# A change to a kernel

A Trainium2 kernel in raw Bass. Each change is traced through the code before it is run; then its result is given, and at the end why.

## The inputs

The reference program's inputs, by name, type and shape:

~~~text
x: float32 [16, 128, 256]
ctx_1024: float32 [16, 128, 256]
g_xattn: float32 [1]
g_ffn: float32 [1]
L0_xattn_ln_g: float32 [256]
L0_xattn_ln_b: float32 [256]
L0_xattn_cln_g: float32 [256]
L0_xattn_cln_b: float32 [256]
L0_xattn_Wq: float32 [256, 1024]
L0_xattn_Wkv: float32 [256, 128]
L0_xattn_Wo: float32 [1024, 256]
L0_xattn_Wff1: float32 [256, 2048]
L0_xattn_Wff2: float32 [1024, 256]
L0_ffn_gate_w: float32 [8, 256]
L0_ffn_up_w: float32 [8, 256, 256]
L0_ffn_up_b: float32 [8, 256]
L0_ffn_down_w: float32 [8, 256, 256]
L0_ffn_down_b: float32 [8, 256]
L0_ffn_sh_up_w: float32 [256, 256]
L0_ffn_sh_up_b: float32 [256]
L0_ffn_sh_down_w: float32 [256, 256]
L0_ffn_sh_down_b: float32 [256]
~~~

## The kernel

This version passes the check below. Parts that the changes do not touch are left out, as marked.

~~~python
from contextlib import ExitStack
import numpy as np
import concourse.bass as bass
from concourse import mybir
F32 = mybir.dt.float32
F32R = mybir.dt.float32r
I32 = mybir.dt.int32
ALU = mybir.AluOpType
ACT = mybir.ActivationFunctionType
AX = mybir.AxisListType
P = 128
NB, D = 16, 256
H, DH = 16, 64
FF = 1024
NE, HID = 8, 256
KT = D // P
NG = NB // 2
GT = 2 * P
NU = 8
# ... lines 20 to 31 left out
def mix_index(name, g, first, last):
    if g is None:
        return MIX_PRO.index(name)
    if first:
        return len(MIX_PRO) + MIX_FIRST.index(name)
    base = len(MIX_PRO) + len(MIX_FIRST) - len(MIX_MID)
    return g * len(MIX_MID) + (base + (MIX_LAST if last else MIX_MID).index(name))
def ln_base(call):
    return call * LN_STEPS
def mix_bank(name, g, first, last):
    if g is None or first:
# ... lines 43 to 51 stand in the diff
PARK_FROM = 2
PARK_STEPS = (2, 4, 5, 7)
STEPS = 4
ST = 4 * P
TPS = ST // P
# ... lines 57 to 76 left out
def program(nc, x, ctx_in, g_xattn, g_ffn, ln_g, ln_b, cln_g, cln_b, Wq, Wkv, Wo, Wff1, Wff2,
            gate_w, up_w, up_b, down_w, down_b, sh_up_w, sh_up_b, sh_down_w, sh_down_b, out):
    stack = ExitStack()
    with stack:
        def sb(name, shape, dt=F32):
            return stack.enter_context(nc.sbuf_tensor(name, shape, dt))
        def sem(name):
            return stack.enter_context(nc.semaphore(name))
# ... lines 85 to 87 left out
        wkv = [sb("wkv_h", [P, KT, P], F32R), sb("wkv_l", [P, KT, P], F32R)]
# ... lines 89 to 94 left out
        gw_t = gate_t[:, 0:4 * NE].rearrange("p (a k e) -> p a k e", a=2, k=KT)
        gw = [[gate_t[:, (KT * a + k) * NE:(KT * a + k) * NE + P] for k in range(KT)] for a in range(2)]
        ones, before = gate_t[:, 4 * NE:4 * NE + P], gate_t[:, 4 * NE + P:4 * NE + 2 * P]
        chosen = gate_t[:, 4 * NE + 2 * P:4 * NE + 2 * P + 3 * NE]
        stage = sb("stage", [P, 2, 1024])
        ident = sb("ident", [P, P])
        NROW = 5 + NE
        cols = sb("cols", [P, KT, NROW])
# ... lines 103 to 111 left out
        cnT, xnT, uT = [[acts[:, 512 * i:512 * (i + 1)].rearrange("p (k n) -> p k n", k=2) for i in (n, n + 1)]
# ... lines 113 to 126 left out
        th = sb("th", [P, GT])
        kvT = th
        u1 = sb("u1", [P, GT])
        uf = sb("uf", [P, GT])
# ... lines 131 to 137 left out
        spare = sb("spare", [P, 4 * ROW + 8])
# ... lines 139 to 208 left out
        hh = q_t.rearrange("p a m n -> p (a m n)").rearrange("p (s a m n) -> p s a m n", s=2, a=2, m=KT)
        hf = norm_probs.rearrange("p s (m n) -> p s m n", m=KT)
# ... lines 211 to 214 left out
        bank = [stack.enter_context(nc.psum_tensor(f"bank{i}", [P, 512], F32)) for i in range(8)]
        sc_ps, t_ps, pv_ps, out_ps, mix_ps = bank[0:2], bank[2], bank[3], bank[4], bank[5:8]
# ... lines 217 to 226 left out
        kv_hi_done = sem("kv_hi_done")
        chunk_hi_done = sem("chunk_hi_done")
        chunk_split_done = [sem(f"chunk_split_done{n}") for n in range(NCA)]
        ring_hi_done = sem("ring_hi_done")
        ring_ready = sem("ring_ready")
# ... lines 232 to 240 left out
        gw_done = sem("gw_done")
        gates_done = sem("gates_done")
        mix_filled = sem("mix_filled")
        mix_freed = sem("mix_freed")
# ... lines 245 to 249 left out
        cnT_ready = sem("cnT_ready")
# ... lines 251 to 267 left out
        tanh_done = sem("tanh_done")
        u1_done = sem("u1_done")
        uh_done = sem("uh_done")
        u_ready = sem("u_ready")
        ff2_done = sem("ff2_done")
# ... lines 273 to 297 left out
        gathered = [sem(f"gathered{i}") for i in range(4)]
        gT_filled = sem("gT_filled")
# ... lines 300 to 309 left out
        y_added = [sem(f"y_added{i}") for i in range(4)]
        up_filled = sem("up_filled")
# ... lines 312 to 318 stand in the diff
        written = sem("written")
        stored = sem("stored")
        block = stack.enter_context(nc.Block())
        def buffer(n):
            if n < NCA:
                i = n % NSTAGE
                return (stage[:, i, :] if i < 2 else spare[:, 0:1024] if i == 2 else slow_stage), i
# ... lines 326 to 332 left out
        def runs(t):
            return 0 <= t < TILES
# ... lines 335 to 347 left out
        def chunk_loads(n):
            s, _ = buffer(n)
            if n >= NCA:
                c = n - NCA
                s = s.rearrange("p (m k n) -> p m k n", m=2, k=KT)
                pair = (sh_up_w, sh_down_w) if c == 0 else (up_w[c - 1], down_w[c - 1])
# ... lines 354 to 360 left out
            if name.startswith("ff1"):
                src = Wff1.rearrange("(k p) (h n) -> p k h n", p=P, h=2)[:, :, :, 256 * i:256 * i + 256]
                dst = s.rearrange("p (k h n) -> p k h n", k=KT, h=2)
                return [(dst[:, k], src[:, k]) for k in range(KT)]
            w = Wff2 if name.startswith("ff2") else Wo
            return [(s.rearrange("p (k n) -> p k n", k=4), w.rearrange("(k p) n -> p k n", p=P)[:, 4 * i:4 * i + 4, :])]
        def stage_value(n):
            parks = 32 * (NG - 2) if n >= NCA and buffer(n)[1] == 0 else 0
# ... lines 369 to 376 stand in the diff
            return rows[2 + TPS * j:2 + TPS * j + TPS].rearrange("b p d -> p b d")
        def halves(bank_ap, two):
            return bank_ap[:, :].rearrange("p (a n) -> p a n", a=two)
        @block.sync
        def _(sp):
            def load_x(g):
                sp.dma_start(xs[:, 2 * g:2 * g + 2, :], x[2 * g:2 * g + 2].rearrange("b p d -> p b d")
                             ).then_inc(x_in[g], 16)
            def load_ctx(g):
                if g > 0:
                    sp.wait_ge(cnorm_done, g)
                sp.dma_start(ct[:, :, :], ctx_in[2 * g:2 * g + 2].rearrange("b p d -> p b d")
                             ).then_inc(ctx_loaded, 16)
            def load_chunk(n):
                buf = buffer(n)[1]
                before = [m for m in range(n) if buffer(m)[1] == buf]
                if before:
                    split(sp, before[-1])
                for dst, src in chunk_loads(n):
# ... lines 396 to 406 stand in the diff
            load_ctx(2)
            load_chunk(NCA)
            split(sp, 8)
            split(sp, 9)
            for g in range(1, NG - 1):
                if g > 1:
                    sp.wait_ge(park_stored, 32 * (g - 1))
# ... lines 414 to 419 left out
                sp.wait_ge(park_lo, 4 * g)
                for i, part in enumerate(park_parts):
                    sp.dma_start(parked[e - PARK_FROM, :, i::2, :],
                                 part.bitcast(F32).rearrange("p (m k) n -> p m (k n)", m=2)).then_inc(park_stored, 16)
            sp.wait_ge(park_stored, 32 * (NG - 2))
            for c in (1, 2):
                load_chunk(NCA + c)
            sp.wait_ge(pad_done, 3)
            sp.wait_ge(starts_done, 1)
# ... lines 429 to 445 left out
            sp.wait_ge(wo_done, NG * NU)
            sp.wait_ge(bias_stored, 16)
            sp.wait_ge(down_sums_stored, 16)
# ... lines 449 to 454 left out
            def load_tile(t):
                unit = units.pop(t)
                sp.dma_start(rows_g[:, t % 4, :], by_tile[bass.ds(unit, 1)].rearrange("a p n -> p (a n)")
                             ).then_inc(gathered[t % 4], 16)
            by_tile = slot_rows.rearrange("(a p) n -> a p n", p=P)
            sp.wait_ge(dn_freed, USE_DOWN[0] + 2)
            sp.dma_start(tiles_of(out, 0), xs[:, 0:TPS, :]).then_inc(written, 16)
            sp.wait_ge(tables_done, 1)
            units = {t: tile_unit(t) for t in range(4)}
            sp.wait_ge(routed, 64 * (NG + 1))
            for t in range(TILES):
# ... lines 466 to 471 stand in the diff
        def _(pool):
            pool.memset(ident[:, :], 0.0).then_inc(ident_done, 1)
# ... lines 474 to 484 left out
            pool.iota(token_step, [[0, 2]], base=GT, channel_multiplier=0)
            pool.memset(before.bitcast(F32), 1.0).then_inc(sort_consts, 1)
            pool.wait_ge(sort_consts, 1)
            pool.affine_select(out=before, in_=before.bitcast(F32), compare_op=ALU.is_gt, fill=0.0,
# ... lines 489 to 499 stand in the diff
                                   ).then_inc(ready, 1)
            def expert_lo(c):
                src, dst = expert_split(c)
                pool.wait_ge(ring_hi_done, c + 1)
                for m in range(2):
                    for k in range(KT):
                        done = pool.tensor_tensor(dst[:, 2 * m + 1, k], src[:, m, k], dst[:, 2 * m, k].bitcast(F32),
                                                  ALU.subtract)
                done.then_inc(ring_ready, 1)
# ... lines 509 to 511 left out
            def iteration(g, first=False, last=False):
                for s in range(NU):
                    u = g * NU + s
                    pool.wait_ge(rden_done, u + 1)
                    pool.tensor_tensor(pr[:, s % 2], pr[:, s % 2],
                                       rden[:, s % 2, :].unsqueeze(2).broadcast_to((P, 4, P)),
                                       ALU.mult).then_inc(probs_ready, 1)
# ... lines 519 to 524 stand in the diff
                        pool.wait_ge(token_done, g + 1)
# ... lines 526 to 528 left out
                    if s == 5 and not first:
                        pool.wait_ge(routed, g * 64)
                        pool.tensor_tensor(tokens, tokens, token_step.unsqueeze(2).broadcast_to((P, 2, NE)), ALU.add
# ... lines 532 to 534 left out
                    if s in PARK_STEPS and not first and not last:
                        k = PARK_STEPS.index(s)
                        pool.wait_ge(park_hi, g * 4 + (k - 3))
                        pool.tensor_tensor(park_parts[1][:, k], park_src[:, k], park_parts[0][:, k].bitcast(F32),
                                           ALU.subtract).then_inc(park_lo, 1)
# ... lines 540 to 559 left out
                    if s == 4 and last:
                        pool.wait_ge(pad_done, 3)
                        for i in range(4):
                            r = slice(32 * i, 32 * i + 32)
# ... lines 564 to 570 stand in the diff
                    transposed_lo(xnT, g * 2 + 4, xnT_ready)
# ... lines 572 to 575 left out
            split_lo(2)
# ... lines 577 to 583 stand in the diff
            iteration(NG - 1, last=True)
# ... lines 585 to 593 left out
                send(xrow_last, k)
# ... lines 595 to 605 stand in the diff
            pool.wait_ge(stored, 16 * (TPS - 1))
            for t in range(TILES):
# ... lines 608 to 623 left out
                pool.indirect_dma_start(out_rows, bass.IndirectOffsetOnAxis(ap=meta[:, t, 0:1].bitcast(I32), axis=0),
                                        ys[:, at:at + D], None, compute_op=ALU.add).then_inc(y_added[t % 4], 16)
# ... lines 626 to 628 left out
        def _(act):
# ... lines 630 to 638 left out
            def keys_hi(g, first, last):
# ... lines 640 to 643 left out
                act.activation(kvT[:, :], b[:, 0:GT], ACT.Copy).then_inc(kvT_done, 1)
# ... lines 645 to 648 left out
            def values_hi(g, first, last):
                b = mix_ps[mix_bank("V", g, first, last)]
                act.wait_ge(mix_filled, mix_index("V", g, first, last) + 1)
                if g is not None:
                    act.wait_ge(pv_filled, g * NU + NU)
                act.activation(vv[0][:, :, DH:2 * DH], turned_values(b), ACT.Copy).then_inc(vh_done, 1)
            def queries_hi(pair, g, first, last):
                b = mix_ps[mix_bank(f"QP{pair}", g, first, last)]
                act.wait_ge(mix_filled, mix_index(f"QP{pair}", g, first, last) + 1)
                act.activation(q[0][:, 2 * pair:2 * pair + 2, :], halves(b, 2), ACT.Copy).then_inc(qh_done, 1)
            def attended_hi(u, very_first):
# ... lines 660 to 662 left out
                act.activation(oT[0][:, :, :], attended, ACT.Copy).then_inc(oh_done, 1)
            def probs_hi(u, very_first):
                act.wait_ge(pT_filled, u + 1)
# ... lines 666 to 679 stand in the diff
                        attended_hi(u - 2, first and s == 2)
                    if s < NU:
# ... lines 682 to 686 left out
                        for h in range(4):
# ... lines 688 to 706 stand in the diff
                        act.activation(park_parts[0][:, k], park_src[:, k], ACT.Copy).then_inc(park_hi, 1)
# ... lines 708 to 711 left out
                    if s == 5 and not first:
                        act.wait_ge(x1norm_done, g)
                        act.wait_ge(routed, g * 64)
                        act.activation(xrow[:, :, 0:D], xn[:, 0:2, :], ACT.Copy).then_inc(row_copied, 1)
# ... lines 716 to 719 left out
                    if s == 4 and not first:
                        act.wait_ge(mix_filled, mix_index("X1T", g, first, last) + 1)
# ... lines 722 to 731 left out
            def x1_hi(g, b):
                act.activation(xmT[0][:, :, bass.ds(g * GT, GT)], halves(b, KT), ACT.Copy).then_inc(xmh_done, 1)
# ... lines 734 to 736 left out
            def expert_hi(c):
                src, dst = expert_split(c)
                landed(act, NCA + c)
                act.activation(dst[:, 0::2], src, ACT.Copy).then_inc(ring_hi_done, 1)
            def split_hi(n):
                src, hi, _ = chunk_split(n)
                landed(act, n)
                act.activation(hi, src, ACT.Copy).then_inc(chunk_hi_done, 1)
            split_hi(1)
            split_hi(2)
            act.wait_ge(gates_loaded, 32)
# ... lines 748 to 760 stand in the diff
                iteration(g)
            iteration(NG - 1, last=True)
            def hidden_hi(step):
                def activate(m):
                    act.wait_ge(up_filled, step * KT + m + 1)
                    if step >= 2:
                        act.wait_ge(h_ready, (step - 2) * KT + m + 1)
                    act.activation(hf[:, step % 2, m, :], up_ps[2 * (step % 2) + m][:, :], ACT.Silu, bias=cols[:, m, 4:5]
                                   ).then_inc(silu_done, 1)
                def high_part(m):
                    act.wait_ge(silu_done, step * KT + m + 1)
                    if m == 0 and step >= 2:
                        act.wait_ge(dn_filled, USE_DOWN[step - 2] + 1)
                    act.activation(hh[:, step % 2, 0, m, :], hf[:, step % 2, m, :], ACT.Copy).then_inc(hh_done, 1)
# ... lines 775 to 790 left out
            def tile_step(t, c):
# ... lines 792 to 798 left out
                if runs(t - 3):
# ... lines 800 to 803 left out
                    act.activation(ys[:, (n % RING) * D:(n % RING) * D + D], y_biased[(c + 1) % 2], ACT.Copy,
                                   scale=meta[:, n, 1:2]).then_inc(y_copied, 1)
# ... lines 806 to 810 left out
        def _(dve):
# ... lines 812 to 875 left out
            def keys_lo(g, first, last, gn):
# ... lines 877 to 886 left out
                done.then_inc(mix_freed, 1)
                if g is not None and not first:
                    dve.wait_ge(mix_freed, mix_index("K", g, first, last) + 1)
            def values_lo(g, first, last, gn):
                b = mix_ps[mix_bank("V", g, first, last)]
                dve.wait_ge(vh_done, gn + 1)
                dve.tensor_tensor(vv[1][:, :, DH:2 * DH], turned_values(b), vv[0][:, :, DH:2 * DH].bitcast(F32),
                                  ALU.subtract).then_inc(mix_freed, 1)
            def queries_lo(pair, g, first, last, gn):
                b = mix_ps[mix_bank(f"QP{pair}", g, first, last)]
# ... lines 897 to 906 stand in the diff
            dve.wait_ge(zeros_done, 1)
# ... lines 908 to 913 left out
            dve.wait_ge(cols_filled, 1)
# ... lines 915 to 945 stand in the diff
                                  ).then_inc(o_ready, 1)
            def x1_lo(g, b):
                at = bass.ds(g * GT, GT)
                dve.wait_ge(xmh_done, g + 1)
                return dve.tensor_tensor(xmT[1][:, :, at], halves(b, KT), xmT[0][:, :, at].bitcast(F32), ALU.subtract)
            def iteration(g, first=False, last=False):
                call = g + 1
                lo, hi = 4 if last else 0, 4 if first else 6
                at_step = 0
                def small_steps(count):
                    nonlocal at_step
                    for at_step in range(at_step, at_step + count):
# ... lines 958 to 963 stand in the diff
                        dve.wait_ge(scores_filled, u + 1)
                        if not (first and s < 2):
# ... lines 966 to 971 stand in the diff
                        if not last:
                            dve.wait_ge(ctx_loaded, g * 16 + 32)
                        small_steps(2)
# ... lines 975 to 995 left out
                    if s == 6 and not first:
                        take_logits(g - 1, mix_ps[mix_bank("GL", g, first, last)]).then_inc(mix_freed, 1)
                        dve.wait_ge(mix_freed, mix_index("GL", g, first, last) + 1)
# ... lines 999 to 1005 left out
                    if s < NU:
                        dve.wait_ge(exp_done, u + 1)
# ... lines 1008 to 1013 stand in the diff
                        dve.wait_ge(pTh_done, u)
                        dve.tensor_tensor(pT[1][:, :], t_ps[:, :], pT[0][:, :].bitcast(F32), ALU.subtract
                                          ).then_inc(pT_ready, 1)
                    if s == 5 and not first:
                        dve.wait_ge(mix_filled, mix_index("GL", g, first, last) + 1)
# ... lines 1019 to 1038 stand in the diff
                        choose(g - 1)
                        choice_total(g - 1)
# ... lines 1041 to 1092 left out
            def hot_choices(n):
                dve.wait_ge(route_step, n * ROUTE_STEPS + 3)
                dve.tensor_tensor(hot, top_e.unsqueeze(3).broadcast_to((P, 2, 2, NE)),
                                  iota_e.unsqueeze(1).unsqueeze(1).broadcast_to((P, 2, 2, NE)), ALU.is_equal
                                  ).then_inc(route_step, 1)
# ... lines 1098 to 1161 left out
            def hidden_lo(step, ms=(0, 1)):
                for m in ms:
                    dve.wait_ge(hh_done, step * KT + m + 1)
                    dve.tensor_tensor(hh[:, step % 2, 1, m, :], hf[:, step % 2, m, :], hh[:, step % 2, 0, m, :].bitcast(F32),
                                      ALU.subtract).then_inc(h_ready, 1)
            def add_shared(j, pairs_of=(0, 1)):
                for pair in pairs_of:
                    use = USE_DOWN[j] + pair
                    at = xs[:, TPS * j + 2 * pair:TPS * j + 2 * pair + 2, :]
                    dve.wait_ge(dn_filled, use)
                    dve.wait_ge(dn_freed, use)
                    dve.scalar_tensor_tensor(at, halves(dn_ps[use % 4], 2), gates[:, 1:2], at, ALU.mult, ALU.add
                                             ).then_inc(dn_freed, 1)
# ... lines 1175 to 1238 left out
            token_ranks(gl[:, GT + 2 * NE:]).then_inc(dn_freed, 1)
# ... lines 1240 to 1244 left out
            add_shared(0)
            hidden_lo(2)
            dve.wait_ge(pad_done, 3)
# ... lines 1248 to 1257 stand in the diff
                nonlocal experts_of
                w, k = divmod(max(t - 2, 0), WINDOW)
                k += min(t - 2, 0)
# ... lines 1261 to 1266 stand in the diff
                    dve.wait_ge(bias_in, 32)
                if runs(t):
                    e = dve.snap((experts_of >> (SHIFT * (k + 2))) & (NE - 1))
                    dve.wait_ge(tile_up_filled, t + 1)
                    dve.tensor_tensor(biased[c % 2][:, :], bank[2 + c % 2][:, 0:HID], up_bias[:, bass.ds(e * HID, HID)],
                                      ALU.add).then_inc(tile_biased, 1)
                if runs(t + 2):
                    dve.wait_ge(xgh_done, t + 3)
                    dve.tensor_tensor(xg[1][:, c % 2], halves(bank[c % 2], 4)[:, 0:2, :], xg[0][:, c % 2].bitcast(F32),
                                      ALU.subtract).then_inc(xg_ready, 1)
                if runs(t - 1):
                    dve.wait_ge(hTh_done, t)
                    dve.tensor_tensor(hsT[1][(c + 1) % 2][:, :, :], halves(bank[4 + (c + 1) % 2], 4)[:, 0:2, :],
                                      hsT[0][(c + 1) % 2][:, :, :].bitcast(F32), ALU.subtract).then_inc(hT_ready, 1)
                if t == -1:
# ... lines 1282 to 1290 stand in the diff
                    dve.wait_ge(tile_down_filled, t - 1)
                    if t > TILES:
                        dve.wait_ge(y_copied, t - 3)
                    dve.tensor_tensor(y_biased[c % 2], bank[6 + c % 2][:, 0:D], down_bias[:, bass.ds(e * D, D)],
                                      ALU.add).then_inc(down_biased, 1)
            tile_loop(tile_step)
        @block.tensor
        def _(pe):
# ... lines 1299 to 1302 left out
            def mix(name, g, first, last):
                n = mix_index(name, g, first, last)
                if not (isinstance(n, int) and n < 3):
                    pe.wait_ge(mix_freed, n - 2)
# ... lines 1307 to 1313 left out
            def norm_T(name, g, first, last, gn):
# ... lines 1315 to 1317 left out
                transposes(b, xn[:, 0:2] if isx else xn[:, 2:4]).then_inc(mix_filled, 1)
            def keys(g, first, last, gn):
                b = mix("K", g, first, last)
                if g is not None and not first:
                    count_choices(b[:, GT:], g - 1).then_inc(ranks_filled, 1)
                pe.wait_ge(cnT_ready, gn + 1)
                for k in range(KT):
                    done = matmul3(b[:, 0:GT], [w[:, k, :] for w in wkv], [t[:, k, :] for t in cnT], k == 0, k == KT - 1)
                done.then_inc(mix_filled, 1)
            def values(g, first, last, gn):
# ... lines 1328 to 1330 left out
                    done = pe.transpose(b[:, i * P:(i + 1) * P], kvT[:, i * P:(i + 1) * P], ident[:, :])
                done.then_inc(mix_filled, 1)
# ... lines 1333 to 1338 stand in the diff
                        done = matmul3(b[:, i * GT:(i + 1) * GT], [w[:, k, m * P:(m + 1) * P] for w in wq],
                                       [t[:, k, :] for t in xnT], k == 0, k == KT - 1)
                done.then_inc(mix_filled, 1)
            def logits(b, g):
                for k in range(KT):
                    done = matmul3(b[:, 0:GT], [w[k] for w in gw],
# ... lines 1345 to 1369 left out
            def project(u, s, last_of_group):
# ... lines 1371 to 1377 left out
                for m in range(2):
                    done = pe.matmul(at, oT[1][:, m, :], wo[0][:, 2 * (s // 2) + m, :], start=False,
# ... lines 1380 to 1388 stand in the diff
                        pe.wait_ge(exp_done, u - 1)
                    if s in (0, 2):
                        n = (mix_index("KV"[s // 2], None, False, False) if first
                             else mix_index(f"QP{s // 2}", g - 1, False, False))
                        pe.wait_ge(mix_freed, n + 1)
                    if s in (4, 6):
                        pe.wait_ge(mix_freed, mix_index(f"QP{s // 2}", g, first, last) + 1)
# ... lines 1396 to 1413 left out
                for s in range(NU + 2):
# ... lines 1415 to 1427 left out
                    if s == 4 and not first:
                        b = mix("X1T", g, first, last)
                        pe.wait_ge(x1norm_done, g)
                        transposes(b, xn[:, 0:2]).then_inc(mix_filled, 1)
                    if s == 5 and not first:
                        gl = mix("GL", g, first, last)
                        pe.wait_ge(gw_done, 2)
                        pe.wait_ge(mix_freed, mix_index("X1T", g, first, last) + 1)
                        logits(gl, g - 1).then_inc(mix_filled, 1)
# ... lines 1437 to 1442 left out
                    if s == NU and last:
                        count_choices(mix("RK", g, first, last)[:, GT:], g - 1).then_inc(ranks_filled, 1)
                    if s == NU:
                        attend(u - 2, s, False)
                    if 1 <= s <= NU:
                        pe.wait_ge(probs_ready, u)
                        if not (first and s == 1):
                            pe.wait_ge(pT_ready, u - 1)
                        for h in range(4):
# ... lines 1452 to 1458 stand in the diff
                        for b in range(2):
                            for n, w in enumerate(wf2):
                                pe.matmul(out_ps[:, b * D:(b + 1) * D], uT[0][:, (s - 1) % 2, b * P:(b + 1) * P],
                                          w[:, s - 1, :], start=s == 1 and b == 0 and n == 0, stop=False,
                                          skip_group_check=True)
                        pe.wait_ge(u_ready, u)
# ... lines 1465 to 1467 left out
                        done.then_inc(ff2_done, 1)
# ... lines 1469 to 1486 left out
            for k in range(KT):
                done = pe.transpose(bank[0][:, k * NROW:(k + 1) * NROW], rows[:, k * P:(k + 1) * P],
                                    ident[0:NROW, 0:NROW])
# ... lines 1490 to 1492 left out
            keep_busy(12)
# ... lines 1494 to 1501 stand in the diff
            keys(None, False, False, 0)
# ... lines 1503 to 1511 left out
            def shared_up(j, parts=((0, 0), (0, 1), (1, 0), (1, 1))):
                for m, k in parts:
# ... lines 1514 to 1516 left out
                                   [t[:, k, j * ST:(j + 1) * ST] for t in xmT], k == 0, k == KT - 1)
# ... lines 1518 to 1527 stand in the diff
                    for k in range(KT):
                        done = matmul3(b, [hh[:, j % 2, a, k, t * P:(t + 1) * P] for a in range(2)],
                                       [shared[:, 2 + a, k, 0:D] for a in range(2)], k == 0, k == KT - 1)
                    if t % 2 == 1:
                        done.then_inc(dn_filled, 1)
# ... lines 1533 to 1544 left out
            pe.wait_ge(mix_freed, len(MIX_PRO) + len(MIX_FIRST) + (NG - 2) * len(MIX_MID) + len(MIX_LAST))
# ... lines 1546 to 1551 left out
            shared_down(0, (0,))
            pe.wait_ge(lgt_done, NG)
            turn_logits(gl, lgT_last)
            shared_down(0, (1, 2))
            count_choices(gl[:, GT + 2 * NE:], NG - 1).then_inc(ranks_filled, 1)
            shared_down(0, (3,))
# ... lines 1558 to 1566 stand in the diff
                k += min(t - 2, 0)
                if t == -2:
                    pe.wait_ge(silu_done, KT * (TPS - 1))
                if t == 0:
                    pe.wait_ge(silu_done, KT * TPS)
                    pe.wait_ge(ring_ready, NPOS)
# ... lines 1573 to 1625 left out
~~~

## The check

Each version is built for the chip and then run in the instruction-level simulator with its race detector on. The run must end, and the outputs must be finite and agree with the reference within bounds. A version can fail by a data race, a semaphore race, a deadlock, NaN or inf, wrong values, a read of memory that it has not written, or a refusal by the build. The simulator fills memory that was never written with NaN and refuses most reads of bytes that still belong to an earlier tile.

## Change 1, to the kernel above

~~~diff
--- before.py
+++ after.py
@@ -43,9 +43,10 @@
         return mix_index(name, g, first, last) % 3
     return (len(MIX_PRO) + len(MIX_FIRST) + (MIX_LAST if last else MIX_MID).index(name)) % 3
 CHUNKS_A = ["wkv", "wq0", "wq1", "ff1_0", "ff2_0", "wo_0", "ff1_1", "ff1_2", "ff2_1", "wo_1", "ff1_3"]
-EARLY = 6
 CHUNK_SLOT = {0: [6], 1: [7], 2: [8], 3: [9], 4: [10]}
-LO_ON_POOL = (2, 4, 5, 6, 7, 8, 9, 10)
+LO_ON_POOL = (2, 4, 5, 7, 8, 9, 10)
+HI_ORDER = (1, 2, 3, 4, 6, 5, 7, 8, 9, 10)
+LO_PARTS = {1: 2, 2: 2, 4: 4}
 NSTAGE = 4
 NCA = len(CHUNKS_A)
 NPOS = 3
@@ -312,7 +313,6 @@
         silu_done = sem("silu_done")
         hh_done = sem("hh_done")
         h_ready = sem("h_ready")
-        last_h_ready = sem("last_h_ready")
         dn_filled = sem("dn_filled")
         gl_filled = sem("gl_filled")
         dn_freed = sem("dn_freed")
@@ -369,8 +369,11 @@
             return 16 * sum(len(chunk_loads(m)) for m in range(n + 1) if buffer(m)[1] == buffer(n)[1]) + parks
         def landed(eng, n):
             eng.wait_ge(stage_full[buffer(n)[1]], stage_value(n))
-        def split(eng, n):
-            eng.wait_ge(chunk_split_done[n] if n < NCA else ring_ready, 1 if n < NCA else n - NCA + 1)
+        def split(eng, n, part=None):
+            if n >= NCA:
+                eng.wait_ge(ring_ready, n - NCA + 1)
+            else:
+                eng.wait_ge(chunk_split_done[n], LO_PARTS.get(n, 1) if part is None else part)
         def turned_values(b):
             return b[:, 0:2 * P].rearrange("p (i n) -> p i n", i=2)[:, :, DH:P]
         def tiles_of(rows, j):
@@ -396,11 +399,14 @@
                     sp.dma_start(dst, src).then_inc(stage_full[buf], 16)
             load_ctx(0)
             load_x(0)
-            for n in range(NCA):
+            for n in range(5):
                 load_chunk(n)
-                if n == EARLY - 1:
-                    load_ctx(1)
-                    load_x(1)
+            load_chunk(6)
+            load_ctx(1)
+            load_x(1)
+            load_chunk(5)
+            for n in range(7, NCA):
+                load_chunk(n)
             for g in range(2, NG):
                 load_x(g)
             sp.dma_start(bias_copy[0], up_b).then_inc(bias_stored, 16)
@@ -466,6 +472,8 @@
                 if t >= 4:
                     units[t] = tile_unit(t)
                     sp.wait_ge(meta_ready, t - 3)
+                    if t < 6:
+                        sp.wait_ge(gT_filled, t - 3)
                 load_tile(t)
             sp.wait_ge(written, 16)
         @block.gpsimd
@@ -489,11 +497,12 @@
                                base=0, pattern=[[1, P]], channel_multiplier=-1).then_inc(sort_consts, 1)
             def split_lo(n):
                 src, hi, lo = chunk_split(n)
-                pool.wait_ge(chunk_hi_done, n)
+                pool.wait_ge(chunk_hi_done, HI_ORDER.index(n) + 1)
                 for i in range(4):
                     src_i, hi_i, lo_i = [t[:, i] if len(t.shape) == 3 else t[:, 256 * i:256 * i + 256] for t in (src, hi, lo)]
                     done = pool.tensor_tensor(lo_i, src_i, hi_i.bitcast(F32), ALU.subtract)
-                done.then_inc(chunk_split_done[n], 1)
+                    if (i + 1) % (4 // LO_PARTS.get(n, 1)) == 0:
+                        done.then_inc(chunk_split_done[n], 1)
             def transposed_lo(dst, count, ready):
                 pool.wait_ge(tfh_done, count)
                 pool.tensor_tensor(dst[1][:, :, :], tf[:, :, :], dst[0][:, :, :].bitcast(F32), ALU.subtract
@@ -519,6 +528,8 @@
                     pool.wait_ge(uh_done, u + 1)
                     pool.tensor_tensor(uT[1][:, s % 2, :], uf[:, :], uT[0][:, s % 2, :].bitcast(F32),
                                        ALU.subtract).then_inc(u_ready, 1)
+                    if first and s == 0:
+                        split_lo(5)
                     if s == 0 and not first:
                         pool.wait_ge(slots_done, g)
                         pool.wait_ge(row_copied, g)
@@ -564,7 +575,7 @@
                             pool.dma_start(out[0, r, :], pad_row[r, 0:D]).then_inc(y_added[i], 16)
                     if s in (4, 5) and last:
                         expert_lo(s - 4)
-                    if first:
+                    if first and s > 0:
                         for n in CHUNK_SLOT.get(s, []):
                             split_lo(n)
                 if not last:
@@ -577,7 +588,6 @@
             pool.wait_ge(down_sums_done, 1)
             pool.dma_start(bias_copy[1], down_rows).then_inc(down_sums_stored, 16)
             split_lo(4)
-            split_lo(5)
             iteration(0, first=True)
             with pool.Fori(1, NG - 1) as g:
                 iteration(g)
@@ -595,11 +605,6 @@
             def store_tiles(j):
                 pool.wait_ge(dn_freed, USE_DOWN[j] + 2)
                 pool.dma_start(tiles_of(out, j), xs[:, TPS * j:TPS * j + TPS, :]).then_inc(stored, 16)
-            for m in range(KT):
-                step = TPS - 1
-                pool.wait_ge(hh_done, step * KT + m + 1)
-                pool.tensor_tensor(hh[:, step % 2, 1, m, :], hf[:, step % 2, m, :], hh[:, step % 2, 0, m, :].bitcast(F32),
-                                   ALU.subtract).then_inc(last_h_ready, 1)
             for j in range(1, TPS):
                 store_tiles(j)
             pool.wait_ge(written, 16)
@@ -666,14 +671,26 @@
                 if not very_first:
                     act.wait_ge(pv_filled, u)
                 act.activation(pT[0][:, :], t_ps[:, :], ACT.Copy).then_inc(pTh_done, 1)
+            def hidden_high(s, g, first, last):
+                u = g * NU + s
+                act.wait_ge(mix_freed, mix_index(f"FF{s}", g, first, last) + 1)
+                if not (first and s < 2):
+                    act.wait_ge(ff2_done, u - 1)
+                act.activation(uT[0][:, s % 2, :], uf[:, :], ACT.Copy).then_inc(uh_done, 1)
+            def hidden_tanh(s, g, first, last):
+                u = g * NU + s
+                b = mix_ps[mix_bank(f"FF{s}", g, first, last)]
+                act.wait_ge(mix_filled, mix_index(f"FF{s}", g, first, last) + 1)
+                if not (first and s == 0):
+                    act.wait_ge(u1_done, u)
+                act.activation(th[:, :], b[:, GT:2 * GT], ACT.Tanh, scale=0.5).then_inc(tanh_done, 1)
             def iteration(g, first=False, last=False):
                 for s in range(NU + 2):
                     u = g * NU + s
-                    if 1 <= s <= NU:
-                        act.wait_ge(mix_freed, mix_index(f"FF{s - 1}", g, first, last) + 1)
-                        if not (first and s < 3):
-                            act.wait_ge(ff2_done, u - 2)
-                        act.activation(uT[0][:, (s - 1) % 2, :], uf[:, :], ACT.Copy).then_inc(uh_done, 1)
+                    if 1 <= s <= NU and not (first and s == 1):
+                        hidden_high(s - 1, g, first, last)
+                    if first and s == 0:
+                        hidden_tanh(s, g, first, last)
                     if s == NU + 1 and last:
                         expert_hi(2)
                     if s >= 2:
@@ -688,19 +705,17 @@
                             done = act.activation(pr[:, s % 2, h, :], sc_ps[s % 2][:, h * P:(h + 1) * P], ACT.Exp,
                                                   bias=nmax[:, s % 2, h:h + 1], accum_out=den[:, s % 2, h:h + 1])
                         done.then_inc(exp_done, 1)
+                    if first and s == 0:
+                        hidden_high(s, g, first, last)
                     if first:
-                        for n in CHUNK_SLOT.get(s, []):
+                        for n in [5] if s == 0 else CHUNK_SLOT.get(s, []):
                             split_hi(n)
                     if s == NU and not last:
                         transposed_hi("TXx", g, first, last, xnT[0])
                     if 1 <= s <= NU:
                         probs_hi(u - 1, first and s == 1)
-                    if s < NU:
-                        b = mix_ps[mix_bank(f"FF{s}", g, first, last)]
-                        act.wait_ge(mix_filled, mix_index(f"FF{s}", g, first, last) + 1)
-                        if not (first and s == 0):
-                            act.wait_ge(u1_done, u)
-                        act.activation(th[:, :], b[:, GT:2 * GT], ACT.Tanh, scale=0.5).then_inc(tanh_done, 1)
+                    if s < NU and not (first and s == 0):
+                        hidden_tanh(s, g, first, last)
                     if s in PARK_STEPS and not first and not last:
                         k = PARK_STEPS.index(s)
                         act.wait_ge(stage_full[0], g * 32 + stage_value(8))
@@ -748,13 +763,16 @@
             act.activation(gates[:, :], gates_in[:, :], ACT.Tanh).then_inc(gates_done, 1)
             transposed_hi("TXx", None, False, False, xnT[0])
             split_hi(3)
+            landed(act, 0)
+            act.activation(wkv[0][:, :, :], stage[:, 0, 0:KT * P].rearrange("p (k n) -> p k n", k=KT), ACT.Copy
+                           ).then_inc(kv_hi_done, 1)
             transposed_hi("TXc", None, False, False, cnT[0])
             queries_hi(0, None, False, False)
             queries_hi(1, None, False, False)
             keys_hi(None, False, False)
             values_hi(None, False, False)
             split_hi(4)
-            split_hi(5)
+            split_hi(6)
             iteration(0, first=True)
             act.sem_inc(row_copied, 1)
             with act.Fori(1, NG - 1) as g:
@@ -897,10 +915,23 @@
                 dve.wait_ge(qh_done, gn * 4 + (pair + 1))
                 dve.tensor_tensor(q[1][:, 2 * pair:2 * pair + 2, :], halves(b, 2),
                                   q[0][:, 2 * pair:2 * pair + 2, :].bitcast(F32), ALU.subtract).then_inc(mix_freed, 1)
-            def early_lo(n):
+            def early_lo(n, part=0):
                 src, hi, lo = chunk_split(n)
-                dve.wait_ge(chunk_hi_done, n)
+                dve.wait_ge(chunk_hi_done, HI_ORDER.index(n) + 1)
+                if n == 1:
+                    src, hi, lo = [t[:, 512 * part:512 * part + 512] for t in (src, hi, lo)]
                 dve.tensor_tensor(lo, src, hi.bitcast(F32), ALU.subtract).then_inc(chunk_split_done[n], 1)
+            def gate_parts():
+                gate_cols = cols[:, :, 5:NROW]
+                dve.tensor_copy(gw_t[:, 0], gate_cols).then_inc(gw_done, 1)
+                dve.wait_ge(gw_done, 1)
+                dve.tensor_tensor(gw_t[:, 1], gate_cols, gw_t[:, 0].bitcast(F32), ALU.subtract).then_inc(gw_done, 1)
+            def key_weights():
+                landed(dve, 0)
+                kv = stage[:, 0, 0:KT * P].rearrange("p (k n) -> p k n", k=KT)
+                dve.wait_ge(kv_hi_done, 1)
+                dve.tensor_tensor(wkv[1][:, :, :], kv, wkv[0][:, :, :].bitcast(F32), ALU.subtract
+                                  ).then_inc(chunk_split_done[0], 1)
             for t in (*kz, *vv):
                 last = dve.memset(t[:].bitcast(F32), 0.0)
             last.then_inc(zeros_done, 1)
@@ -915,31 +946,23 @@
             dve.tensor_copy(cols[:, :, :], bank[0][:, 0:KT * NROW].rearrange("p (k n) -> p k n", k=KT)
                             ).then_inc(cols_done, 1)
             dve.wait_ge(cols_done, 1)
-            landed(dve, 0)
-            kv = stage[:, 0, 0:KT * P].rearrange("p (k n) -> p k n", k=KT)
-            dve.tensor_copy(wkv[0][:, :, :], kv).then_inc(kv_hi_done, 1)
-            dve.wait_ge(kv_hi_done, 1)
-            dve.tensor_tensor(wkv[1][:, :, :], kv, wkv[0][:, :, :].bitcast(F32), ALU.subtract
-                              ).then_inc(chunk_split_done[0], 1)
             def first_lo(dst, count, ready):
                 dve.wait_ge(tfh_done, count)
                 dve.tensor_tensor(dst[1], tf[:, :, :], dst[0].bitcast(F32), ALU.subtract).then_inc(ready, 1)
             transposed("TXx", None, False, False, 0)
-            early_lo(1)
+            early_lo(1, 0)
             first_lo(xnT, 1, xnT_ready)
             transposed("TXc", None, False, False, 0)
-            gate_cols = cols[:, :, 5:NROW]
-            dve.tensor_copy(gw_t[:, 0], gate_cols).then_inc(gw_done, 1)
-            dve.wait_ge(gw_done, 1)
-            dve.tensor_tensor(gw_t[:, 1], gate_cols, gw_t[:, 0].bitcast(F32), ALU.subtract).then_inc(gw_done, 1)
+            key_weights()
+            first_lo(cnT, 2, cnT_ready)
             dve.wait_ge(down_rows_in, 32)
             dve.tensor_tensor(down_rows, down_rows, shared_rows, ALU.add).then_inc(down_sums_done, 1)
-            first_lo(cnT, 2, cnT_ready)
             queries_lo(0, None, False, False, 0)
             early_lo(3)
             queries_lo(1, None, False, False, 0)
             keys_lo(None, False, False, 0)
             values_lo(None, False, False, 0)
+            early_lo(1, 1)
             def attended_lo(u):
                 dve.wait_ge(oh_done, u + 1)
                 dve.tensor_tensor(oT[1][:, :, :], attended, oT[0][:, :, :].bitcast(F32), ALU.subtract
@@ -958,6 +981,21 @@
                         norm_step(call, at_step, lo, hi, None if last else g + 1, None if last else g + 1,
                                   None if first else g - 1, (xnorm_done, g + 1))
                     at_step += 1
+                def hidden_values(s):
+                    u = g * NU + s
+                    b = mix_ps[mix_bank(f"FF{s}", g, first, last)]
+                    dve.wait_ge(tanh_done, u + 1)
+                    dve.scalar_tensor_tensor(u1[:, :], th[:, :], 1.0, b[:, GT:2 * GT], ALU.add, ALU.mult
+                                             ).then_inc(u1_done, 1)
+                    if s in (1, 2, 3):
+                        small_steps(1)
+                    if s == 6 and not first:
+                        hot_choices(g - 1)
+                    dve.wait_ge(u1_done, u + 1)
+                    if not (first and s == 0):
+                        dve.wait_ge(u_ready, u)
+                    dve.scalar_tensor_tensor(uf[:, :], b[:, 0:GT], 0.5, u1[:, :], ALU.mult, ALU.mult
+                                             ).then_inc(mix_freed, 1)
                 for s in range(NU + 2):
                     u = g * NU + s
                     if s < NU:
@@ -966,6 +1004,8 @@
                             dve.wait_ge(exp_done, u - 1)
                         dve.tensor_reduce(nmax[:, s % 2, :], halves(sc_ps[s % 2], 4), AX.X, ALU.max, negate=True
                                           ).then_inc(nmax_done, 1)
+                    if first and s == 0:
+                        hidden_values(s)
                     if s == 0 and not first:
                         residual(g - 1)
                         dve.wait_ge(x1_done, g)
@@ -1008,6 +1048,9 @@
                         if not (first and s < 2):
                             dve.wait_ge(probs_ready, u - 1)
                         dve.reciprocal(rden[:, s % 2, :], den[:, s % 2, :]).then_inc(rden_done, 1)
+                    if first and s == 0:
+                        early_lo(6)
+                        gate_parts()
                     if s == 6 and not first:
                         best_experts(g - 1)
                     if 1 <= s <= NU:
@@ -1019,20 +1062,8 @@
                         dve.tensor_copy(lgT, mix_ps[mix_bank("GL", g, first, last)][0:NE, 0:GT]).then_inc(lgt_done, 1)
                     if s == 6 and not first:
                         expert_numbers(g - 1)
-                    if s < NU:
-                        b = mix_ps[mix_bank(f"FF{s}", g, first, last)]
-                        dve.wait_ge(tanh_done, u + 1)
-                        dve.scalar_tensor_tensor(u1[:, :], th[:, :], 1.0, b[:, GT:2 * GT], ALU.add, ALU.mult
-                                                 ).then_inc(u1_done, 1)
-                        if s in (1, 2, 3):
-                            small_steps(1)
-                        if s == 6 and not first:
-                            hot_choices(g - 1)
-                        dve.wait_ge(u1_done, u + 1)
-                        if not (first and s == 0):
-                            dve.wait_ge(u_ready, u)
-                        dve.scalar_tensor_tensor(uf[:, :], b[:, 0:GT], 0.5, u1[:, :], ALU.mult, ALU.mult
-                                                 ).then_inc(mix_freed, 1)
+                    if s < NU and not (first and s == 0):
+                        hidden_values(s)
                     if s == 4 and not first:
                         x1_lo(g - 1, mix_ps[mix_bank("X1T", g, first, last)]).then_inc(mix_freed, 1)
                     if s == 6 and not first:
@@ -1248,10 +1279,11 @@
             dve.wait_ge(pads_stored, 16 * (NE + 1 + NPAD))
             tables()
             add_shared(1)
+            hidden_lo(TPS - 1)
             window_table()
+            add_shared(2)
             dve.wait_ge(tables_done, 2)
             experts_of = dve.value_load(window[0:1, 0:1])
-            add_shared(2)
             add_shared(3, (0,))
             turn_margins()
             def tile_step(t, c):
@@ -1261,6 +1293,9 @@
                 def pick_meta(n, at):
                     e = dve.snap((experts_of >> (SHIFT * at)) & (NE - 1))
                     dve.tensor_copy(meta[:, n, :], rows_g[:, n % 4, bass.ds(e * 2 + D, 2)]).then_inc(meta_ready, 1)
+                if t in (-2, -1):
+                    dve.wait_ge(gathered[t + 2], 16)
+                    pick_meta(t + 2, t + 2)
                 if t > 2 and k == 0:
                     experts_of = dve.value_load(window[w:w + 1, 0:1])
                 if t == 0:
@@ -1282,9 +1317,7 @@
                     add_shared(3, (1,))
                 if t == 1:
                     turn_table()
-                    for n in range(3):
-                        pick_meta(n, n)
-                if t >= 1 and runs(t + 2):
+                if t >= 0 and runs(t + 2):
                     pick_meta(t + 2, k + 4)
                 if runs(t - 2):
                     e = dve.snap((experts_of >> (SHIFT * k)) & (NE - 1))
@@ -1333,6 +1366,9 @@
             def queries(pair, g, first, last, gn):
                 b = mix(f"QP{pair}", g, first, last)
                 pe.wait_ge(xnT_ready, gn + 1)
+                if first and pair == 2:
+                    split(pe, 1)
+                    split(pe, 2)
                 for i in range(2):
                     m = 2 * pair + i
                     for k in range(KT):
@@ -1380,9 +1416,9 @@
                                      stop=last_of_group and m == 1, skip_group_check=True)
                 done.then_inc(wo_done, 1)
             def iteration(g, first=False, last=False):
-                def chunk(n):
+                def chunk(n, part=None):
                     if first:
-                        split(pe, n)
+                        split(pe, n, part)
                 def scores(s):
                     u = g * NU + s
                     if not (first and s < 2):
@@ -1452,7 +1488,7 @@
                             done = pe.transpose(t_ps[:, h * P:(h + 1) * P], pr[:, (s - 1) % 2, h, :], ident[:, :])
                         done.then_inc(pT_filled, 1)
                     if 1 <= s <= NU:
-                        chunk([4, 8][(s - 1) // 4])
+                        chunk([4, 8][(s - 1) // 4], s if s < 5 else None)
                         if s == 1 and not first:
                             pe.wait_ge(x1_done, g)
                         pe.wait_ge(uh_done, u)
@@ -1494,8 +1530,8 @@
             norm_T("TXx", None, False, False, 0)
             norm_T("TXc", None, False, False, 0)
             keep_busy(20)
-            split(pe, 1)
-            split(pe, 2)
+            split(pe, 1, 1)
+            split(pe, 2, 1)
             queries(0, None, False, False, 0)
             queries(1, None, False, False, 0)
             split(pe, 0)
@@ -1518,10 +1554,7 @@
                     if k == KT - 1:
                         done.then_inc(up_filled, 1)
             def shared_down(j, tiles=range(TPS)):
-                if j < TPS - 1:
-                    pe.wait_ge(h_ready, KT * j + KT)
-                else:
-                    pe.wait_ge(last_h_ready, KT)
+                pe.wait_ge(h_ready, KT * j + KT)
                 for t in tiles:
                     use = USE_DOWN[j] + t // 2
                     b = (down_bank(use) if t % 2 == 0 else dn_ps[use % 4])[:, t % 2 * D:t % 2 * D + D]
@@ -1558,9 +1591,9 @@
             shared_up(3)
             shared_down(1)
             shared_down(2)
+            shared_down(3)
             pe.wait_ge(tables_done, 2)
             experts_of = pe.value_load(window[0:1, 0:1])
-            shared_down(3)
             def tile_step(t, c):
                 nonlocal experts_of
                 w, k = divmod(max(t - 2, 0), WINDOW)
~~~

### Trace

1. Inventory of the hunks.
- Constants: `EARLY` goes. `LO_ON_POOL` loses 6. `HI_ORDER` and `LO_PARTS` (1:2, 2:2, 4:4) are new.
- Semaphores: `last_h_ready` goes.
- `split`: gains `part`.
- SP: loads 0..4, 6, ctx/x 1, 5, 7..10. `load_tile(4)` and `load_tile(5)` also wait on `gT_filled`.
- Pool: `split_lo` waits by `HI_ORDER` and increments in parts. `split_lo(5)` moves to step 0 of the first iteration, chunk 6 leaves Pool, and the last `hh` low part leaves Pool.
- ACT: `hidden_high` and `hidden_tanh` are factored out, with s=0 of the first iteration reordered. It gains the `wkv[0]` copy and a new chunk order.
- DVE: `early_lo` parts, `gate_parts`, `key_weights`, `hidden_values`, `early_lo(6)`, `hidden_lo(TPS - 1)`, earlier `pick_meta`.
- PE: partial waits on chunks 1, 2 and 4; `shared_down(3)` waits `h_ready` and moves before the `value_load`.

2. Does `chunk_hi_done` still count the right chunk? ACT issues 1, 2, 3, 4, 6, then 5 at s=0, then 7, 8, 9, 10 at s=1..4. `HI_ORDER.index(n) + 1` gives 1, 2, 3, 4, 5 (chunk 6), 6 (chunk 5), 7, 8, 9, 10. Every lo wait names its own chunk's increment. Low parts: DVE does 1, 3, 6; Pool does 2, 4, 5, then 7..10 under `if first and s > 0`. Slot 0's [6] is skipped on Pool and replaced by [5] on ACT, so no chunk is done twice or missed.

3. Do the parts add up? Pool chunk 2: `(i + 1) % 2 == 0` at i=1 and 3 gives 2. Chunk 4: `% 1` gives 4. Others: `% 4` gives 1. Chunk 1: `early_lo(1, 0)` and `early_lo(1, 1)` give 2. SP's reuse waits take the full value: chunk 6 waits chunk 2 at 2, chunk 5 waits chunk 1 at 2, chunk 8 waits chunk 4 at 4. Buffers are n % 4, so moving 6 ahead of 5 keeps order within each buffer (2,6,10 and 1,5,9), and `stage_value` stays right.

4. Do partial waits cover what PE reads? Queries 0 and 1 read `w[:, k, m * P:...]` with m=0..3, columns 0..511. With wq0 and wq1 each a 1024-wide flat row block per k, part 1 is exactly columns 0..511 (two 256 slices on Pool, one 512 slice on DVE). `chunk_split` is left out, but its flat form fits both slicings. Pair 2 in the first iteration waits for both full counts before m=4..7. For ff2_0, step s reads `w[:, s - 1, :]` after `chunk(4, s)`; s=1..4 need slices 0..3, incremented 1..4. At s=5 the index becomes chunk 8 and part None, one increment.

5. Key weights. ACT waits `landed(act, 0)`, copies into `wkv[0]`, increments `kv_hi_done`; DVE waits it, writes `wkv[1]`, increments `chunk_split_done[0]`. PE has `split(pe, 0)` before `keys`, and SP overwrites buffer 0 with chunk 4 only after that same increment, so both readers of the stage are finished. Cycle? ACT order is TXx, hi 3, kv, TXc; DVE order is lo 1, xnT, transposed TXc, key weights, cnT. ACT's kv copy needs chunks 3 and 0, both loaded before SP blocks at 4. No cycle.

6. SP progress. Chunk 4 waits split 0; 6 waits Pool's chunk 2; ctx 1 waits `cnorm_done` 1 from the prologue; 5 waits `early_lo(1, 1)`, which follows `values_lo` and needs none of the later loads. ACT `split_hi(6)` before the iteration needs only chunk 6. At s=0, ACT `split_hi(5)` then waits a load that can be issued. Pool `split_lo(5)` follows `u_ready` and waits 6, met by that ACT copy.

7. First iteration, s=0. ACT: tanh (needs FF0 filled), exp (needs nmax), `hidden_high(0)` (needs FF0 freed). DVE: nmax, `hidden_values(0)` (needs `tanh_done` 1), rden (`exp_done` 1), `early_lo(6)`, `gate_parts`. PE needs no exp for scores at s<2. Each wait has its producer earlier on the other queue. `MIX_FIRST` is left out, so whether DVE frees another entry before FF0 cannot be read; the visible s=0 branches between the old and new places free none.

8. `th` is also `kvT`, and tanh now comes before exp. Are the old readers done? PE's transposes of `kvT` fill V, and ACT's `values_hi` waits that fill before the iteration. Whether `keys_lo` reads `kvT` is in left-out lines.

9. `hidden_high` arithmetic: at old step s+1 the wait was `u' - 2` = u-1, skipped for s'<3, which is s<2. The new text equals it. `uf` is rewritten at s=1 only after `u_ready` 1, which Pool posts after `uh_done` 1. Both readers are covered. `hidden_tanh(1)` waits `u1_done` 1 before overwriting `th`.

10. Gates: `gate_parts` posts `gw_done` 1 and 2 with a wait between, which matters because the Trainium skill's page "VectorE: DVE Perf Modes" says the drain does not make a same-engine read after write safe. PE waits `gw_done` 2 before logits, first in iteration 1.

11. Last shared step. PE: up(3), down(1), down(2), down(3). DVE: `add_shared(1)`, `hidden_lo(3)`, `window_table`, `add_shared(2)`. ACT's hh step 3 waits `dn_filled` of step 1, which PE posts before `shared_down(3)`. DVE's overwrite of `hh[:, 1, 1]` follows that through `hh_done`. `h_ready` reaches KT*3+KT = 8, matching PE's wait. The removed Pool waits guarded its own read of `hf`, gone with it; `store_tiles` keeps `dn_freed`.

12. Earlier `pick_meta`. At t=-2 and -1 it picks tiles 0 and 1 with shifts 0 and 1 after `gathered[0]` and `gathered[1]` reach 16. At t=0, k = 0 + (-2) = -2, so `k + 4` = 2 for tile 2; at t=1, 3 for tile 3. Later trips are unchanged. Tile 2 has no `gathered` wait, but the same step already waits `xgh_done` 3, downstream of PE's transposes of tile 2.

13. Does early `meta_ready` let SP overwrite `rows_g` too soon? `load_tile(4)` needs `meta_ready` 1, now posted at t=-2 before PE's transpose is ordered. The added `sp.wait_ge(gT_filled, t - 3)` waits 1 for tile 4 and 2 for tile 5. Tile 6 needs `meta_ready` 3, posted after `xgh_done` 3, so slot 2 has been transposed. DVE's `gathered[0] >= 16` wait precedes `meta_ready` 1, so tile 4's increments cannot race it. The lines incrementing `gT_filled` are left out; one per tile is the consistent reading.

14. Cycle at t=-2? DVE waits on SP's first gathers. They need `dn_freed` from `add_shared(0)`, `tables_done` 1 and `routed`, whose sends precede `store_tiles` on Pool. None needs `add_shared(3, (1,))` at t=-1. That progresses.

15. Weighing: no fault found. The riskiest new access is the reload of `rows_g` slots 0 and 1 behind early `meta_ready`, closed by the `gT_filled` wait. Residual doubt lies in left-out lines: what `meta` aliases, the order in `MIX_FIRST`, and the shapes in `chunk_split`. The forecast is a pass.

Verdict before the run: it passes the check (chance of passing: 80 in 100).

### Result

The version passed the check.

## Why change 1 passed

A near version failed with a data race:

~~~text
RaceCondition: Single-core race (core 0)
WRITE(spare) without proper synchronization with prior op READ(spare) which is PE instruction #3403, but this WRITE is only synchronized with PE instructions through #3390. The current op is SDMA packets on HWDGE queue of SP (qSPDynamicHW) engines 0,1,2,3,4,5,6,7,8,9,10,11,12,13,14,15 (#91 on engine 0).
Prior Instruction I-8495 :  PE Matmult wait:S[gathered0]>=16 out=[dt.float32@bank0_set:[[512, 128], [1, 128]]] in=[dt.float32@ident_set:[[128, 128], [1, 128]], dt.float32@spare_set:[[1096, 128], [1, 128]]] start_tensor_calc=True stop_tensor_calc=True is_transpose=True tile_size=(128, 128) tile_position=(0, 0) 
[cut]
~~~

From that version to this one:

~~~diff
--- before.py
+++ after.py
@@ -473,4 +473,6 @@
                     units[t] = tile_unit(t)
                     sp.wait_ge(meta_ready, t - 3)
+                    if t < 6:
+                        sp.wait_ge(gT_filled, t - 3)
                 load_tile(t)
             sp.wait_ge(written, 16)
~~~

The easiest place to break was the reuse of `rows_g` slots 0 and 1. In the kernel before the change `pick_meta` for tiles 0 to 2 ran at `t == 1`, after the same step's `dve.wait_ge(xgh_done, t + 3)`, a wait for 4. So `meta_ready` also implied that PE had transposed those rows.

The change picks tiles 0 and 1 at t = -2 and -1, after only `dve.wait_ge(gathered[t + 2], 16)`. The `meta_ready` increment for such a tile then says that DVE has read its columns and nothing about PE's read of that tile.

SP waits `meta_ready` 1 and 2 before `load_tile(4)` and `load_tile(5)`, which write slots 0 and 1. The added `sp.wait_ge(gT_filled, t - 3)` waits for 1 and 2 and so orders the DMA behind PE's reads. Tile 2 is picked after `xgh_done` 3, so tile 6 needs no extra wait.

The near version lacks just that wait. Its message has an SP DMA writing `spare` against PE #3403, a transpose that waits `S[gathered0]>=16`, while the DMA was ordered only through PE #3390. The writer is likely `load_tile(4)`; the message names no tile.

The rule comes from message and code: an overwrite must be ordered after every reader, on each engine.

The trace in hindsight. The forecast was right. Step 13 decided it: it found that early `meta_ready` no longer covers PE's transpose, and closed slots 0 and 1 with the `gT_filled` wait and slot 2 with `xgh_done` 3. The near version's race bears this out.

Step 13 took one `gT_filled` increment per tile from left-out lines; the clean run agrees with it. Step 4 rested on the left-out `chunk_split`, step 7 on `MIX_FIRST`, and step 8 on `keys_lo`; step 15 also left open what `meta` aliases. The pass settles these for the simulator only; a chip run is not run.

To carry over. When a consumer's read of a shared ring slot is moved earlier and its semaphore also gates the slot's reload, list every other engine that reads the slot and check that the reload still waits for each one.
